# A change to a kernel

A Trainium2 kernel in raw Bass. Each change is traced through the code before it is run; then its result is given, and at the end why.

## The inputs

The reference program's inputs, by name, type and shape:

~~~text
L0_attn_hidden_states: float32 [8, 512, 128]
L0_attn_Wq: float32 [128, 128]
L0_attn_bq: float32 [128]
L0_attn_Wk: float32 [128, 128]
L0_attn_bk: float32 [128]
L0_attn_Wv: float32 [128, 128]
L0_attn_bv: float32 [128]
L0_attn_Wo: float32 [384, 128]
L0_attn_bo: float32 [128]
L0_attn_Wg: float32 [128, 3]
L0_attn_bg: float32 [3]
L0_attn_Wc: float32 [512, 128]
L0_attn_bc: float32 [128]
L0_attn_Ws: float32 [128, 1]
L0_attn_bs: float32 [1]
L0_ffn_Wq: float32 [1024, 128]
L0_ffn_keys: float32 [8, 32, 2, 64]
L0_ffn_W_down: float32 [8192, 128]
L0_ffn_W_up: float32 [8192, 128]
~~~

## The kernel

This version passes the check below. Parts that the changes do not touch are left out, as marked.

~~~python
from contextlib import ExitStack
import concourse.bass as bass
from concourse import mybir
from concourse.alu_op_type import AluOpType as ALU
F32 = mybir.dt.float32
BF16 = mybir.dt.bfloat16
ACT = mybir.ActivationFunctionType
AX_X = mybir.AxisListType.X
P = 128
RATIO = 4
SELECT_K = 64
WINDOW = 32
STEP_W = WINDOW // 2
N_HEADS = 16
COMP, SEL, WIN = range(3)
HEADS = 8
# ... lines 17 to 21 left out
PAIRS = [(5, 0), (6, 0), (7, 0), (0, 7), (0, 6), (0, 5), (0, 4), (0, 3), (0, 2), (0, 1), (2, 0),
# ... lines 23 to 26 left out
CANDS = len(PAIRS)
THIRDS = CANDS - 1 - 2 * SLOTS
TWO = 2 * CANDS
# ... lines 30 to 39 left out
    for at, (i, j) in enumerate(PAIRS):
# ... lines 41 to 54 left out
def program(nc, x, wq, bq, wk, bk, wv, bv, wo, bo, wg, bg, wc, bc, ws, bs,
            ffn_wq, ffn_keys, ffn_down, ffn_up, out):
    B, L, D = x.shape
    assert D == P and L % P == 0 and B % 2 == 0
    TB = L // P
    TILES = B * TB
    BLOCKS = L // RATIO
    WPT = P // WINDOW
    WKEYS = STEP_W * (WPT - 1) + WINDOW
    WTOK = STEP_W * WPT * (TB - 1) + WKEYS
    CS = BLOCKS + SELECT_K
    LAST = 2
    SCALE = float((D // N_HEADS) ** -0.5)
# ... lines 68 to 70 left out
    with ctx:
# ... lines 72 to 75 left out
        def sem(name):
            return ctx.enter_context(nc.semaphore(name))
# ... lines 78 to 81 left out
        c_bank = bank("c_bank")
        f_bank = bank("f_bank")
        t_bank = bank("t_bank")
# ... lines 85 to 95 left out
        bq_sb, bqs_sb, bk_sb, bv_sb, bc_sb = (sb(n, [P, 1]) for n in ("bq_sb", "bqs_sb", "bk_sb", "bv_sb", "bc_sb"))
# ... lines 97 to 109 left out
        order = sb("order", [P, HEADS, CANDS], BF16)
# ... lines 111 to 113 left out
        x_sb = sb("x_sb", [P, TILES, D])
# ... lines 115 to 119 left out
        geluT = sb("geluT", [TWO, TILES * P])
# ... lines 121 to 136 left out
        kw, vw = (sb(n, [P, WTOK]) for n in ("kw", "vw"))
        xsel = sb("xsel", [SELECT_K, D])
        csT = sb("csT", [P, CS])
        qcs, kcs, vcs = (sb(n, [P, CS]) for n in ("qcs", "kcs", "vcs"))
# ... lines 141 to 153 left out
        s_norm = [sb(f"s_norm{i}", [P, TB, D]) for i in range(2)]
        top = [sb(f"top{i}", [P, VECS, TOPK]) for i in range(2)]
        rest = sb("rest", [P, VECS, KEYS])
        topT = sb("topT", [P, 2 * P])
        gap = [sb(f"gap{i}", [P, HEADS, CANDS]) for i in range(3)]
        slot_gap = sb("slot_gap", [P, HEADS, SLOTS])
        last8 = [sb(f"last8_{i}", [P, HEADS, 8]) for i in range(2)]
        past = sb("past", [P, HEADS, CANDS])
        side = sb("side", [P, HEADS, CANDS], BF16)
        key = sb("key", [P, HEADS, CANDS], BF16)
# ... lines 164 to 167 left out
        drop = sb("drop", [P, HEADS, CANDS])
        den = [sb(f"den{i}", [P, HEADS]) for i in range(2)]
        rden = [sb(f"rden{i}", [P, HEADS]) for i in range(2)]
        prob = [sb(f"prob{i}", [P, HEADS, CANDS]) for i in range(2)]
        wgt = [sb(f"wgt{i}", [P, HEADS, CANDS]) for i in range(2)]
        c_sb = sb("c_sb", [TWO, L])
        actT = sb("actT", [TWO, L])
        tanh_f = sb("tanh_f", [P, TB, D])
        tanh1_f = sb("tanh1_f", [P, TB, D])
        half_f = sb("half_f", [P, TB, D])
        y1 = sb("y1", [P, TB, D])
        y3 = sb("y3", [P, TB, D])
        y_sb = sb("y_sb", [P, TB, D])
# ... lines 181 to 186 left out
        keysT_ready, keysT_out, fold_ready, sim_w_done, expert_of_done, experts_ready, experts_in = (
            sem(n) for n in ("keysT_ready", "keysT_out", "fold_ready", "sim_w_done", "expert_of_done", "experts_ready",
                             "experts_in"))
        gaps_step, gaps_of_done = sem("gaps_step"), sem("gaps_of_done")
        stats1, mean1, norm1_ready, xn_done = (
            sem("stats1"), sem("mean1"), sem("norm1_ready"), [sem("xn_done_even"), sem("xn_done_odd")])
        pool_step = sem("pool_step")
        xt_full, xt_out, side_full, side_out = (sem(n) for n in ("xt_full", "xt_out", "side_full", "side_out"))
        zw_done, z_ready, z_done, gate_ready = (sem(n) for n in ("zw_done", "z_ready", "z_done", "gate_ready"))
        unit_full, unit_out = sem("unit_full"), sem("unit_out")
        sim_ready, sim_top8, sim_used, top_done = sem("sim_ready"), sem("sim_top8"), sem("sim_used"), sem("top_done")
        topT_ready, topT_out, gap_ready, gap_out = (sem(n) for n in ("topT_ready", "topT_out", "gap_ready", "gap_out"))
        slot_gap_done, last8_done, past_done, side_done = (
            sem(n) for n in ("slot_gap_done", "last8_done", "past_done", "side_done"))
        key_done, slot_key_done, key8_done, over_done = (
# ... lines 202 to 209 stand in the diff
            sem(n) for n in ("sel_step", "rank_out", "rankT_ready", "rankT_out", "pick_done"))
        gate_exp, gate_step, gate_sig, gate_inv = (sem(n) for n in ("gate_exp", "gate_step", "gate_sig", "gate_inv"))
        s_ready, max_done, p_exp, rinv_done, rgate_done, p_scaled = (
            sem(n) for n in ("s_ready", "max_done", "p_exp", "rinv_done", "rgate_done", "p_scaled"))
        out_ready, sums2, mean2, squares2, norm2_step, norm2_ready, s_done = (
            sem(n) for n in ("out_ready", "sums2", "mean2", "squares2", "norm2_step", "norm2_ready", "s_done"))
        y_step, y_free, y_done, y_stored = sem("y_step"), sem("y_free"), sem("y_done"), sem("y_stored")
# ... lines 217 to 227 left out
        out_v = out.rearrange("b (t p) d -> p (b t) d", p=P)
# ... lines 229 to 233 left out
        WINDOWS = stage(0, 1, 5)
        SELECTED = stage(1, 3, 6)
        SCORED = stage(1, 3, 6)
        VALUES = stage(2, 3, 6)
        EXPS = stage(2, 4, 7)
        OUT = stage(3, 5, 8)
        MOMENTS = stage(4, 5, 8)
# ... lines 241 to 243 left out
        def _(sp):
# ... lines 245 to 253 left out
            for dst, src in ((wq_sb, wq), (wk_sb, wk), (wv_sb, wv)):
                sp.dma_start(dst[:, :], src[:, :]).then_inc(w_late, 16)
            for dst, src in ((bq_sb, bq), (bk_sb, bk), (bv_sb, bv), (bc_sb, bc)):
                sp.dma_start(dst[:, :], src.rearrange("(n a) -> n a", a=1)).then_inc(w_late, 16)
            sp.dma_start(wc_sb[:, :, :], wc.rearrange("(r p) n -> p r n", p=P)).then_inc(w_late, 16)
            sp.dma_start(wo_sb[:, :, :], wo.rearrange("(r p) n -> p r n", p=P)).then_inc(w_late, 16)
            for j in range(TB):
                sp.dma_start(vww[WKEYS:WKEYS + 1, j, :], bo.rearrange("(a n) -> a n", a=1)).then_inc(w_late, 16)
            sp.wait_ge(consts, CONSTS)
            sp.dma_start(pT_win[WKEYS:WKEYS + 1, :, :], ones_row[:, :].rearrange("a (t p) -> a t p", t=TB)
                         ).then_inc(w_late, 16)
            def store_y(b):
# ... lines 266 to 275 stand in the diff
            sp.dma_start(out_v[:, TILES - LAST:TILES, :], y_sb[:, TB - LAST:TB, :]).then_inc(y_stored, 16)
            sp.wait_ge(y_stored, 16 * (B + 1))
        @block.gpsimd
        def _(pool):
            steps = [0]
            def step(ins):
# ... lines 282 to 303 left out
            for g, (b0, b1) in enumerate(NORM_GROUPS):
# ... lines 305 to 314 left out
                for b in range(b0, b1):
                    if b in POOL_NORMS:
                        for t in range(TB * b, TB * b + TB):
                            last = nc.gpsimd.tensor_scalar(xn_all[:, t, :], x_sb[:, t, :], rstd1[:, t:t + 1],
                                                           nmr1[:, t:t + 1], ALU.mult, ALU.add)
                        last.then_inc(xn_done[b % 2], 1)
            def past_of(n):
                pool.wait_ge(last8_done, n + 1)
                if n >= 1:
                    pool.wait_ge(side_done, n)
# ... lines 325 to 330 stand in the diff
                    pool.wait_ge(out_by_done, n)
                nc.gpsimd.tensor_tensor(over[:, :, :], key[:, :, :],
                                        key8[:, :, 7:8].to_broadcast([P, HEADS, CANDS]),
                                        ALU.subtract).then_inc(over_done, 1)
            def drop_of(n):
                pool.wait_ge(out_by_done, n + 1)
                if n >= 1:
                    pool.wait_ge(den_done, n)
                nc.gpsimd.tensor_tensor(drop[:, :, :], gap[n % 3][:, :, :], out_by[:, :, :],
                                        ALU.add).then_inc(drop_done, 1)
            def weigh(n):
                d = n % 2
                pool.wait_ge(rden_done, n + 1)
                if n >= 2:
                    pool.wait_ge(c_ready, n - 1)
                nc.gpsimd.tensor_tensor(wgt[d][:, :, :], prob[d][:, :, :],
                                        rden[d][:, :].unsqueeze(2).to_broadcast([P, HEADS, CANDS]),
                                        ALU.mult).then_inc(wgt_done, 1)
# ... lines 349 to 385 left out
            def norm2(b):
                pool.wait_ge(squares2, b + 1)
                nc.gpsimd.tensor_scalar(var2[:, :], sq2[:, :], 1.0 / D, 4e-6, ALU.mult, ALU.add).then_inc(norm2_step, 1)
                pool.wait_ge(norm2_step, 2 * b + 1)
                nc.gpsimd.tensor_tensor(rstd2[:, :], var2[:, :], neg_half[:, 0:TB], ALU.pow).then_inc(norm2_step, 1)
                pool.wait_ge(norm2_step, 2 * b + 2)
                nc.gpsimd.tensor_tensor(nmr2[:, :], nmean2[:, :], rstd2[:, :], ALU.mult).then_inc(norm2_ready, 1)
            def gate_silu(b):
                pool.wait_ge(f_out, b + 1)
                if b >= 1:
                    pool.wait_ge(y_step, 2 * b)
                nc.gpsimd.tensor_tensor(y1[:, :, :], tanh1_f[:, :, :], half_f[:, :, :], ALU.mult).then_inc(y_step, 1)
            def gate_attention(b):
                pool.wait_ge(y_step, 2 * b + 1)
                pool.wait_ge(s_done, b + 1)
                if b >= 1:
                    pool.wait_ge(y_done, b)
                nc.gpsimd.tensor_tensor(y3[:, :, :], y1[:, :, :], s_norm[b % 2][:, :, :],
                                        ALU.mult).then_inc(y_step, 1)
            def add_input(b):
                pool.wait_ge(y_step, 2 * b + 2)
                pool.wait_ge(y_free, b + 1)
                nc.gpsimd.tensor_tensor(y_sb[:, :, :], y3[:, :, :], x_sb[:, bass.ts(b, TB), :],
# ... lines 409 to 420 stand in the diff
                if n >= 1:
                    past_of(n - 1)
# ... lines 423 to 425 left out
                    normalise_gates()
                if n in MOMENTS:
# ... lines 428 to 447 stand in the diff
            for half in range(2):
                act.dma_start(fwq_sb[half * DKEY:(half + 1) * DKEY, :, :],
                              ffn_wq[bass.ts(half, HEADS * DKEY), :].rearrange("(h c) d -> c h d", h=HEADS)
# ... lines 451 to 464 left out
            for b in range(B):
                act.wait_ge(xt_full, b + 1)
                nc.scalar.activation(xT_all[:, bass.ts(b, L)], scratch[b % 2][:, :], ACT.Copy).then_inc(xt_out, 1)
                if b == 0:
                    act.wait_ge(consts, 1)
                    act.wait_ge(zw_in, 16 * ZW_DMAS)
                    for r in range(B):
                        last = nc.scalar.activation(zw_rows[:, r, :, r], zw_sb[:, :], ACT.Copy)
# ... lines 473 to 485 stand in the diff
                                     ACT.Gelu).then_inc(side_out, 1)
            act.wait_ge(w_late, 16 * LATE_DMAS)
            nc.scalar.activation(bqs_sb[:, :], bq_sb[:, :], ACT.Copy, scale=SCALE).then_inc(bqs_done, 1)
            act.wait_ge(bqs_done, 1)
            act.wait_ge(gate_ready, 1)
# ... lines 491 to 505 stand in the diff
                    act.wait_ge(key_done, n)
                nc.scalar.activation(side[:, :, :], past[:, :, :], ACT.Sign).then_inc(side_done, 1)
            def out_by_of(n):
                act.wait_ge(over_done, n + 1)
                if n >= 1:
                    act.wait_ge(drop_done, n)
                nc.scalar.activation(out_by[:, :, :], over[:, :, :], ACT.Relu, scale=OUT_SCALE).then_inc(out_by_done, 1)
            def exps(n):
                d = n % 2
                act.wait_ge(drop_done, n + 1)
                if n >= 2:
                    act.wait_ge(wgt_done, n - 1)
                    act.wait_ge(rden_done, n - 1)
                for h in range(HEADS):
# ... lines 520 to 525 stand in the diff
                    src = scratch[k % 2][0:dst.shape[0], cols:cols + dst.shape[1]]
                    if bias is None:
                        last = nc.scalar.activation(dst, src, ACT.Copy)
                    else:
                        last = nc.scalar.activation(dst, src, ACT.Identity, bias=bias[:, 0:1], scale=scale)
                last.then_inc(unit_out, 1)
            def row_sums(b):
                act.wait_ge(out_ready, b + 1)
                for j in range(TB):
                    last = nc.scalar.activation(spare[:, 0, j, :], out_bank[:, bass.ts(j, D)], ACT.Identity,
                                                accum_out=sum2[:, j:j + 1])
                last.then_inc(sums2, 1)
            def row_squares(b):
                act.wait_ge(sums2, b + 1)
                nc.scalar.activation(nmean2[:, :], sum2[:, :], ACT.Copy, scale=-1.0 / D).then_inc(mean2, 1)
                act.wait_ge(mean2, b + 1)
                for j in range(TB):
                    last = nc.scalar.activation(spare[:, 1, j, :], out_bank[:, bass.ts(j, D)], ACT.Square,
                                                bias=nmean2[:, j:j + 1], accum_out=sq2[:, j:j + 1])
                last.then_inc(squares2, 1)
            def norm_attention(b):
# ... lines 547 to 552 left out
                last.then_inc(s_done, 1)
            def weights_out(b):
                act.wait_ge(c_ready, TB * b + TB)
                if b >= 1:
                    act.wait_ge(act_done, b)
                nc.scalar.activation(c_sb[:, :], c_bank[0:TWO, :], ACT.Copy).then_inc(c_out, 1)
            def silu_parts(b):
                act.wait_ge(f_ready, b + 1)
                if b >= 1:
# ... lines 562 to 584 stand in the diff
            def attention_exps(b):
                act.wait_ge(max_done, b + 1)
                for g in range(TB):
                    nc.scalar.activation(p_win[:, g, :], s_bank[:, bass.ts(g, WKEYS)], ACT.Exp,
# ... lines 589 to 591 left out
                nc.scalar.activation(p_cs[0:SELECT_K, BLOCKS:CS],
                                     s_bank[0:SELECT_K, TB * WKEYS + BLOCKS:TB * WKEYS + CS], ACT.Exp,
                                     bias=nmax[0:SELECT_K, TB + 1:TB + 2],
                                     accum_out=rsum[0:SELECT_K, TB + 1:TB + 2]).then_inc(p_exp, 1)
            def take_probs(b):
# ... lines 597 to 664 stand in the diff
            def stats_of(src, st, mv, counter, before, done):
                for j in range(TB):
# ... lines 667 to 710 left out
            def invert_sums(n):
                d = n % 2
                dve.wait_ge(den_done, n + 1)
                if n >= 2:
                    dve.wait_ge(wgt_done, n - 1)
                nc.vector.reciprocal(rden[d][:, :], den[d][:, :]).then_inc(rden_done, 1)
# ... lines 717 to 725 left out
            def strike_8(n, q):
# ... lines 727 to 737 left out
            def next_8(n, h):
                dve.wait_ge(sim_used, 2 * n + 1 + h)
                for v in range(h * HALF_V, (h + 1) * HALF_V):
                    last = nc.vector.max(top[n % 2][:, v, 8:16], rest[:, v, :])
                last.then_inc(top_done, 1)
            def gaps_of_pairs(n):
                dve.wait_ge(gap_out, n + 1)
                if n >= 1:
                    dve.wait_ge(last8_done, n)
                first = t_bank[:, 0:HEADS * CANDS].rearrange("p (h c) -> p h c", c=CANDS)[:, :, 0:SLOTS]
                nc.vector.tensor_tensor(slot_gap[:, :, :], first, gap[n % 3][:, :, SLOTS:2 * SLOTS],
                                        ALU.min).then_inc(slot_gap_done, 1)
            def gaps_of_thirds(n):
                dve.wait_ge(slot_gap_done, 2 * n + 1)
                nc.vector.tensor_tensor(slot_gap[:, :, 0:THIRDS], slot_gap[:, :, 0:THIRDS],
                                        gap[n % 3][:, :, 2 * SLOTS:CANDS - 1], ALU.min).then_inc(slot_gap_done, 1)
            def last_gaps(n):
                dve.wait_ge(slot_gap_done, 2 * n + 2)
                if n >= 2:
                    dve.wait_ge(past_done, n - 1)
# ... lines 758 to 771 stand in the diff
                                        ALU.min).then_inc(slot_key_done, 1)
            def keys_of_thirds(n):
                dve.wait_ge(slot_key_done, 2 * n + 1)
                nc.vector.tensor_tensor(slot_key[:, :, 0:THIRDS], slot_key[:, :, 0:THIRDS],
# ... lines 776 to 781 stand in the diff
            def chain(n_done, ins):
                ins.then_inc(sel_step, 1)
                dve.wait_ge(sel_step, n_done)
            def select_tokens(n):
                d = n % 2
                dve.wait_ge(sim_ready, n + 1)
                dve.wait_ge(topT_ready, n - 1)
# ... lines 789 to 792 left out
                for r in range(SELECT_K // 8):
# ... lines 794 to 798 left out
                    last = nc.vector.max(top[d][:, 2 * r + 1, 0:8], sim_bank[d][:, bass.ts(2 * r + 1, KEYS)])
                    if 2 * (r + 1) % HALF_V == 0:
                        last.then_inc(sim_top8, 1)
# ... lines 802 to 812 stand in the diff
                nc.vector.reciprocal(gsig[:, :, :], gexp1[:, :, :]).then_inc(gate_sig, 1)
            def invert_gate_sums():
                dve.wait_ge(gate_step, 4)
                nc.vector.reciprocal(gnorm[:, :], gsum[:, :]).then_inc(gate_inv, 1)
# ... lines 817 to 820 left out
            def inverse_row_sums(b):
                dve.wait_ge(p_exp, b + 1)
                nc.vector.reciprocal(rinv[:, :], rsum[:, :]).then_inc(rinv_done, 1)
# ... lines 824 to 826 left out
            def maxima(b):
# ... lines 828 to 832 left out
                nc.vector.tensor_reduce(nmax[0:SELECT_K, TB + 1:TB + 2],
                                        s_bank[0:SELECT_K, TB * WKEYS + BLOCKS:TB * WKEYS + CS], AX_X, ALU.max,
                                        negate=True).then_inc(max_done, 1)
            def turn(n):
# ... lines 837 to 870 stand in the diff
                    invert_gate_sums()
                if b >= 1 and j == 0:
                    pick_matrix(b)
                if n in EXPS:
# ... lines 875 to 902 stand in the diff
            dve.wait_ge(key8_done, n + 1)
# ... lines 904 to 941 stand in the diff
            last_finish(1, 2)
        @block.tensor
        def _(pe):
# ... lines 945 to 978 left out
            def scores(n):
                pe.wait_ge(xt_out, n // TB + 1)
                if n >= 2:
                    pe.wait_ge(sim_used, 2 * n - 2)
                mm(sim_bank[n % 2][:, :], xT_all[:, bass.ts(n, P)], sim_w[:, :],
                   start=True, stop=True).then_inc(sim_ready, 1)
            def top_columns(n):
                pe.wait_ge(top_done, 2 * n + 2)
                if n >= 1:
                    pe.wait_ge(slot_gap_done, 2 * n - 1)
                for k in range(2):
                    last = nc.tensor.transpose(
                        t_bank[:, bass.ts(k, P)],
                        top[n % 2][:, bass.ts(k, HALF_V), :].rearrange("p v r -> p (v r)"), ident[:, :])
                last.then_inc(topT_ready, 1)
            def pair_gaps(n):
                pe.wait_ge(topT_out, n + 1)
                for k in range(2):
                    last = mm(t_bank[:, bass.ts(k, HALF_H * CANDS)], topT[:, bass.ts(k, P)],
                              gaps_of[:, :, :].rearrange("p h c -> p (h c)"), start=True, stop=True)
                last.then_inc(gap_ready, 1)
# ... lines 1000 to 1032 left out
            def project_selected(b):
# ... lines 1034 to 1072 left out
            def attention_out(b):
# ... lines 1074 to 1089 left out
                        mm(o, pT_cs[0:SELECT_K, 1, :], vwc[0:SELECT_K, 1, :], start=False, stop=False)
                    last = mm(o, pT_win[:, j, :], vww[:, j, :], start=False, stop=True)
# ... lines 1092 to 1098 stand in the diff
                    pair_gaps(n - 1)
                if n in OUT:
                    attention_out(OUT[n])
                if n in WINDOWS:
                    project_windows(WINDOWS[n])
                if n == 1:
                    pe.wait_ge(rank_out, 1)
# ... lines 1106 to 1115 stand in the diff
                    values_out(VALUES[n])
                if b >= 1 and j == 3:
# ... lines 1118 to 1126 left out
            for b in range(B):
                last = logits(b)
                if b == 0:
                    scores(1)
# ... lines 1131 to 1136 stand in the diff
                mm(c_bank[:, 0:TWO], down_sb[:, k, :], expert_of[:, k, :], start=(k == 0), stop=(k == 1))
            for k in range(2):
                mm(c_bank[:, P:P + CANDS], part_id[:, k, :], expert_of[:, k, 0:CANDS], start=(k == 0), stop=(k == 1))
            for k in range(2):
# ... lines 1141 to 1148 stand in the diff
                    for t in range(TB):
                        last = nc.tensor.transpose(z_bank[:, bass.ts(t, 4 * B)], z_sb[:, bass.ts(t, P)],
# ... lines 1151 to 1182 left out
~~~

## The check

Each version is built for the chip and then run in the instruction-level simulator with its race detector on. The run must end, and the outputs must be finite and agree with the reference within bounds. A version can fail by a data race, a semaphore race, a deadlock, NaN or inf, wrong values, a read of memory that it has not written, or a refusal by the build. The simulator fills memory that was never written with NaN and refuses most reads of bytes that still belong to an earlier tile.

## Change 1, to the kernel above

~~~diff
--- before.py
+++ after.py
@@ -202,8 +202,10 @@
             sem(n) for n in ("key_done", "slot_key_done", "key8_done", "over_done"))
         out_by_done, drop_done, den_done, rden_done = (
             sem(n) for n in ("out_by_done", "drop_done", "den_done", "rden_done"))
-        last_kept, last_prob, last_wgt, last_act, last_step, last_done = (
-            sem(n) for n in ("last_kept", "last_prob", "last_wgt", "last_act", "last_step", "last_done"))
+        last_past, last_key, last_kept, last_prob, last_den, last_wgt, last_act = (
+            sem(n) for n in ("last_past", "last_key", "last_kept", "last_prob", "last_den", "last_wgt", "last_act"))
+        late_step, late_done, last_step, last_done = (
+            sem(n) for n in ("late_step", "late_done", "last_step", "last_done"))
         wgt_done, c_ready, c_out = (sem(n) for n in ("wgt_done", "c_ready", "c_out"))
         act_done, f_ready, tanh_done, f_out = sem("act_done"), sem("f_ready"), sem("tanh_done"), sem("f_out")
         sel_step, rank_out, rankT_ready, rankT_out, pick_done = (
@@ -266,10 +268,14 @@
                 sp.wait_ge(y_done, b + 1)
                 sp.dma_start(out_v[:, bass.ts(b, TB), :], y_sb[:, :, :]).then_inc(y_stored, 16)
             sp.sem_inc(y_free, 1)
-            for b in range(B - 1):
+            for b in range(B - 2):
                 store_y(b)
                 sp.wait_ge(y_stored, 16 * (b + 1))
                 sp.sem_inc(y_free, 1)
+            sp.wait_ge(late_done, 1)
+            sp.dma_start(out_v[:, bass.ts(B - 2, TB), :], y_sb[:, :, :]).then_inc(y_stored, 16)
+            sp.wait_ge(y_stored, 16 * (B - 1))
+            sp.sem_inc(y_free, 1)
             sp.wait_ge(last_done, 1)
             sp.dma_start(out_v[:, TILES - TB:TILES - LAST, :], y_sb[:, 0:TB - LAST, :]).then_inc(y_stored, 16)
             sp.wait_ge(last_done, 2)
@@ -325,6 +331,13 @@
                 nc.gpsimd.tensor_tensor(past[:, :, :], gap[n % 3][:, :, :],
                                         last8[n % 2][:, :, 7:8].to_broadcast([P, HEADS, CANDS]),
                                         ALU.subtract).then_inc(past_done, 1)
+            def keys_of(n):
+                pool.wait_ge(side_done, n + 1)
+                pool.wait_ge(experts_in, 1)
+                if n >= 1:
+                    pool.wait_ge(over_done, n)
+                    pool.wait_ge(slot_key_done, 2 * n)
+                nc.gpsimd.tensor_tensor(key[:, :, :], side[:, :, :], order[:, :, :], ALU.add).then_inc(key_done, 1)
             def over_of(n):
                 pool.wait_ge(key8_done, n + 1)
                 if n >= 1:
@@ -409,12 +422,16 @@
                                         ALU.add).then_inc(y_done, 1)
             def turn(n):
                 b, j = divmod(n, TB)
-                if n >= 3:
-                    weigh(n - 3)
+                if n >= 2:
+                    keys_of(n - 2)
                 if b >= 1 and j == 3:
                     gelu_times_weights(b - 1)
                 if b >= 2 and j == 2:
-                    gate_attention(b - 2)
+                    gate_silu(b - 2)
+                if b >= 3 and j == 0:
+                    add_input(b - 3)
+                if n >= 3:
+                    weigh(n - 3)
                 if n >= 2:
                     over_of(n - 2)
                     drop_of(n - 2)
@@ -428,20 +445,17 @@
                     norm2(MOMENTS[n])
                 if n in EXPS:
                     scale_probs(EXPS[n])
-                if b >= 2 and j == 1:
-                    gate_silu(b - 2)
                 if b >= 2 and j == 3:
-                    add_input(b - 2)
+                    gate_attention(b - 2)
             for n in range(TILES):
                 turn(n)
+            add_input(B - 3)
+            keys_of(TILES - 2)
+            norm2(B - 1)
+            over_of(TILES - 2)
             weigh(TILES - 3)
-            gate_silu(B - 2)
-            over_of(TILES - 2)
-            gate_attention(B - 2)
             drop_of(TILES - 2)
-            norm2(B - 1)
             weigh(TILES - 2)
-            add_input(B - 2)
         @block.scalar
         def _(act):
             act.dma_start(keys_sb[:, :, :], ffn_keys.rearrange("(t h) k s c -> (h k) t (s c)", t=2)).then_inc(keys_in, 16)
@@ -473,13 +487,24 @@
                     last.then_inc(zw_done, 1)
                 if b + 2 in ACT_NORMS:
                     norm_rows(b + 2)
+            def take_topT(n):
+                act.wait_ge(topT_ready, n + 1)
+                nc.scalar.activation(topT[:, :], t_bank[:, 0:2 * P], ACT.Copy).then_inc(topT_out, 1)
+            def take_gaps(n):
+                act.wait_ge(gap_ready, n + 1)
+                if n >= 3:
+                    act.wait_ge(drop_done, n - 2)
+                nc.scalar.activation(gap[n % 3][:, :, :].rearrange("p h c -> p (h c)"), t_bank[:, 0:HEADS * CANDS],
+                                     ACT.Copy).then_inc(gap_out, 1)
             act.wait_ge(z_ready, 1)
             nc.scalar.activation(z_sb[:, :], z_bank[0:4 * B, :], ACT.Identity, bias=bz_sb[:, 0:1]).then_inc(z_done, 1)
+            take_topT(0)
             act.wait_ge(experts_ready, 1)
             nc.scalar.activation(downT[:, :], c_bank[:, 0:TWO], ACT.Copy)
             nc.scalar.activation(order[:, :, :], c_bank[:, P:P + CANDS].unsqueeze(1).to_broadcast([P, HEADS, CANDS]),
                                  ACT.Copy, scale=1.0 / (TOPK * TOPK))
             nc.scalar.activation(up_sb[:, :], c_bank[0:TWO, 2 * P:3 * P], ACT.Copy).then_inc(experts_in, 1)
+            take_gaps(0)
             for b in range(B):
                 act.wait_ge(side_full, b + 1)
                 nc.scalar.activation(geluT[:, bass.ts(b, L)], side_bank[b % 2][0:TWO, :],
@@ -491,15 +516,6 @@
             nc.scalar.activation(gexp[:, :, :, :],
                                  z_bank[:, 0:4 * TILES].rearrange("p (t g b) -> p g t b", g=4, b=B)[:, 1:4, :, :],
                                  ACT.Exp, scale=-1.0).then_inc(gate_exp, 1)
-            def take_topT(n):
-                act.wait_ge(topT_ready, n + 1)
-                nc.scalar.activation(topT[:, :], t_bank[:, 0:2 * P], ACT.Copy).then_inc(topT_out, 1)
-            def take_gaps(n):
-                act.wait_ge(gap_ready, n + 1)
-                if n >= 3:
-                    act.wait_ge(drop_done, n - 2)
-                nc.scalar.activation(gap[n % 3][:, :, :].rearrange("p h c -> p (h c)"), t_bank[:, 0:HEADS * CANDS],
-                                     ACT.Copy).then_inc(gap_out, 1)
             def side_of(n):
                 act.wait_ge(past_done, n + 1)
                 if n >= 1:
@@ -520,6 +536,13 @@
                     last = nc.scalar.activation(prob[d][:, h, :], drop[:, h, :], ACT.Exp, scale=-1.0,
                                                 accum_out=den[d][:, h:h + 1])
                 last.then_inc(den_done, 1)
+            def last_exps(n):
+                if n < TILES - 1:
+                    act.wait_ge(drop_done, n + 1)
+                else:
+                    act.wait_ge(last_kept, 2)
+                act.wait_ge(wgt_done, n - 1)
+                nc.scalar.activation(prob[n % 2][:, :, :], drop[:, :, :], ACT.Exp, scale=-1.0).then_inc(last_prob, 1)
             def unit(b, k, outs):
                 act.wait_ge(unit_full, m_unit(b, k) + 1)
                 for dst, cols, bias, scale in outs:
@@ -562,23 +585,28 @@
                     act.wait_ge(y_step, 2 * b - 1)
                 f_v = f_bank[:, :].rearrange("p (t d) -> p t d", t=TB)
                 nc.scalar.activation(tanh_f[:, :, :], f_v, ACT.Tanh, scale=0.5).then_inc(tanh_done, 1)
-                nc.scalar.activation(half_f[:, :, :], f_v, ACT.Copy, scale=0.5)
+                half = nc.scalar.activation(half_f[:, :, :], f_v, ACT.Copy, scale=0.5)
+                if b == B - 2:
+                    half.then_inc(f_out, 1)
+                    return
                 act.wait_ge(tanh_done, b + 1)
                 nc.scalar.activation(tanh1_f[:, :, :], tanh_f[:, :, :], ACT.Identity, bias=1.0).then_inc(f_out, 1)
             def last_silu(k):
                 act.wait_ge(f_ready, B + k)
                 t = slice(LAST * k, LAST * k + LAST)
                 if k == 0:
-                    act.wait_ge(y_step, 2 * B - 3)
+                    act.wait_ge(late_step, 1)
                 f_v = (last_f if k else f_bank)[:, :].rearrange("p (t d) -> p t d", t=TB)[:, t, :]
                 nc.scalar.activation(tanh_f[:, t, :], f_v, ACT.Tanh, scale=0.5)
                 nc.scalar.activation(half_f[:, t, :], f_v, ACT.Copy, scale=0.5).then_inc(f_out, 1)
-            def take_queries(b):
+            def take_windows(b):
                 act.wait_ge(unit_full, m_unit(b, U_QW) + 1)
                 overlap = bass.AP(scratch[U_QW % 2], 0, [[512, P], [STEP_W, L // WINDOW], [1, WINDOW]])
                 nc.scalar.activation(qw[:, :].rearrange("p (w t) -> p w t", t=WINDOW), overlap, ACT.Identity,
                                      bias=bqs_sb[:, 0:1], scale=SCALE).then_inc(unit_out, 1)
                 unit(b, U_KW, [(kw[:, :], 0, bk_sb, 1.0)])
+                unit(b, U_VW, [(vw[:, :], 0, bv_sb, 1.0)])
+                unit(b, U_COMP, [(csT[:, 0:BLOCKS], 0, bc_sb, 1.0)])
             def take_values(b):
                 unit(b, U_VWW, [(vww[0:WKEYS, :, :].rearrange("p t d -> p (t d)"), 0, None, 1.0)])
                 unit(b, U_VWC, [(vwc[:, :, :].rearrange("p t d -> p (t d)"), 0, None, 1.0)])
@@ -597,68 +625,67 @@
                 unit(b, U_PTW, [(pT_win[0:WKEYS, :, :].rearrange("p t q -> p (t q)"), 0, None, 1.0)])
                 unit(b, U_PTC, [(pT_cs[:, 0, :], 0, None, 1.0),
                                 (pT_cs[0:SELECT_K, 1, 0:SELECT_K], P, None, 1.0)])
-            def take_selected(b):
-                unit(b, U_SEL, [(xsel[:, :], 0, None, 1.0)])
-                unit(b, U_SELT, [(csT[:, BLOCKS:CS], 0, None, 1.0)])
-                unit(b, U_QK, [(qcs[:, :], 0, bqs_sb, SCALE), (kcs[:, :], CS, bk_sb, 1.0)])
             def turn(n):
                 b, j = divmod(n, TB)
-                if n >= 1:
+                if n >= 2:
                     take_topT(n - 1)
+                if b >= 1 and j == 3:
+                    weights_out(b - 1)
+                if n >= 3:
+                    side_of(n - 2)
+                if n >= 2:
+                    take_gaps(n - 1)
+                if n in SELECTED:
+                    unit(SELECTED[n], U_SEL, [(xsel[:, :], 0, None, 1.0)])
+                if n >= 3:
+                    exps(n - 3)
+                if n in SELECTED:
+                    unit(SELECTED[n], U_SELT, [(csT[:, BLOCKS:CS], 0, None, 1.0)])
                 if n in OUT:
                     take_probs(OUT[n])
                 if n in NORMED:
                     norm_attention(NORMED[n])
-                if b >= 1 and j == 3:
-                    weights_out(b - 1)
+                if n in MOMENTS and n not in OUT:
+                    row_sums(MOMENTS[n])
+                if n in EXPS:
+                    attention_exps(EXPS[n])
+                if n >= 2:
+                    out_by_of(n - 2)
+                if n in SELECTED:
+                    unit(SELECTED[n], U_QK, [(qcs[:, :], 0, bqs_sb, SCALE), (kcs[:, :], CS, bk_sb, 1.0)])
+                    unit(SELECTED[n], U_V, [(vcs[:, :], 0, bv_sb, 1.0)])
+                if n in VALUES:
+                    take_values(VALUES[n])
                 if n in MOMENTS:
-                    row_sums(MOMENTS[n])
-                if n in VALUES and n not in SELECTED:
-                    take_values(VALUES[n])
-                if n >= 1:
-                    take_gaps(n - 1)
-                if n in MOMENTS:
+                    if n in OUT:
+                        row_sums(MOMENTS[n])
                     row_squares(MOMENTS[n])
                 if n in WINDOWS:
-                    take_queries(WINDOWS[n])
-                if n in SELECTED:
-                    take_selected(SELECTED[n])
-                if n in EXPS:
-                    attention_exps(EXPS[n])
-                if n >= 2:
-                    out_by_of(n - 2)
-                if n in WINDOWS:
-                    unit(WINDOWS[n], U_VW, [(vw[:, :], 0, bv_sb, 1.0)])
-                    unit(WINDOWS[n], U_COMP, [(csT[:, 0:BLOCKS], 0, bc_sb, 1.0)])
-                if n in SELECTED:
-                    unit(SELECTED[n], U_V, [(vcs[:, :], 0, bv_sb, 1.0)])
-                if n in VALUES and n in SELECTED:
-                    take_values(VALUES[n])
+                    take_windows(WINDOWS[n])
                 if b >= 2 and j == 1:
                     silu_parts(b - 2)
-                if n >= 2:
-                    exps(n - 2)
-                if n >= 1:
-                    side_of(n - 1)
                 if n == 1:
+                    side_of(0)
                     act.wait_ge(rankT_ready, 1)
                     nc.scalar.activation(rankT[:, :, :], f_bank[:, 0:TILES].rearrange("p (t b) -> p t b", b=B),
                                          ACT.Copy).then_inc(rankT_out, 1)
             for n in range(TILES):
                 turn(n)
+            row_sums(B - 1)
             take_topT(TILES - 1)
-            row_sums(B - 1)
+            side_of(TILES - 2)
             take_gaps(TILES - 1)
+            row_squares(B - 1)
+            last_exps(TILES - 3)
+            act.wait_ge(last_past, 1)
+            act.wait_ge(key_done, TILES - 1)
+            nc.scalar.activation(side[:, :, :], past[:, :, :], ACT.Sign).then_inc(last_past, 1)
             silu_parts(B - 2)
             out_by_of(TILES - 2)
-            row_squares(B - 1)
-            side_of(TILES - 1)
-            exps(TILES - 2)
             norm_attention(B - 1)
+            last_exps(TILES - 2)
+            last_exps(TILES - 1)
             last_silu(0)
-            act.wait_ge(last_kept, 2)
-            act.wait_ge(wgt_done, TILES - 2)
-            nc.scalar.activation(prob[1][:, :, :], drop[:, :, :], ACT.Exp, scale=-1.0).then_inc(last_prob, 1)
             last_silu(1)
         @block.vector
         def _(dve):
@@ -758,14 +785,11 @@
                 for h in range(HEADS):
                     last = nc.vector.max(last8[n % 2][:, h, :], slot_gap[:, h, :])
                 last.then_inc(last8_done, 1)
-            def keys_of(n):
-                dve.wait_ge(side_done, n + 1)
-                dve.wait_ge(experts_in, 1)
-                if n >= 1:
-                    dve.wait_ge(over_done, n)
-                nc.vector.tensor_tensor(key[:, :, :], side[:, :, :], order[:, :, :], ALU.add).then_inc(key_done, 1)
             def keys_of_pairs(n):
-                dve.wait_ge(key_done, n + 1)
+                if n < TILES - 1:
+                    dve.wait_ge(key_done, n + 1)
+                else:
+                    dve.wait_ge(last_key, 1)
                 if n >= 1:
                     dve.wait_ge(key8_done, n)
                 nc.vector.tensor_tensor(slot_key[:, :, :], key[:, :, 0:SLOTS], key[:, :, SLOTS:2 * SLOTS],
@@ -776,6 +800,8 @@
                                         key[:, :, 2 * SLOTS:CANDS - 1], ALU.min).then_inc(slot_key_done, 1)
             def last_keys(n):
                 dve.wait_ge(slot_key_done, 2 * n + 2)
+                if n >= 1:
+                    dve.wait_ge(over_done, n)
                 for h in range(HEADS):
                     last = nc.vector.max(key8[:, h, :], slot_key[:, h, :])
                 last.then_inc(key8_done, 1)
@@ -802,11 +828,13 @@
                     k += 2
                     dve.wait_ge(sel_step, k)
                     src, dst = dst, (sel_b if dst is sel_a else sel_a)
+                gaps_of_pairs(0)
                 k += 1
                 chain(k, nc.vector.tensor_scalar(sel_mask[:, :], src[:, :], NO_SCORE, None, ALU.is_equal))
                 k += 1
                 chain(k, nc.vector.tensor_tensor_scan(sel_cnt[:, :], sel_mask[:, :], zero_row[0:B, :], 0.0,
                                                       ALU.add, ALU.add))
+                gaps_of_thirds(0)
                 nc.vector.tensor_tensor(sel_rank[:, :], sel_cnt[:, :], sel_mask[:, :], ALU.mult).then_inc(rank_out, 1)
             def invert_gates():
                 dve.wait_ge(gate_step, 1)
@@ -837,34 +865,33 @@
                 b, j = divmod(n, TB)
                 if n != 2:
                     first_8(n)
+                strike_8(n, 0)
+                strike_8(n, 1)
+                if n >= 2:
+                    keys_of_pairs(n - 2)
                 if n in EXPS:
                     maxima(EXPS[n])
-                if n >= 3:
-                    invert_sums(n - 3)
-                if n >= 2:
-                    keys_of(n - 2)
-                strike_8(n, 0)
-                if n >= 2:
-                    keys_of_pairs(n - 2)
-                strike_8(n, 1)
-                if n >= 2:
-                    keys_of_thirds(n - 2)
                 if n == 2:
                     first_pick()
                 strike_8(n, 2)
                 if n >= 2:
+                    keys_of_thirds(n - 2)
+                strike_8(n, 3)
+                if n >= 2:
                     last_keys(n - 2)
-                if n >= 1:
+                if n >= 3:
+                    invert_sums(n - 3)
+                if n >= 2:
                     gaps_of_pairs(n - 1)
-                strike_8(n, 3)
-                if n >= 1:
+                next_8(n, 0)
+                if n >= 2:
                     gaps_of_thirds(n - 1)
-                next_8(n, 0)
-                if n >= 1:
+                next_8(n, 1)
+                if n >= 2:
                     last_gaps(n - 1)
-                next_8(n, 1)
                 if n == 1:
                     select_tokens(2)
+                    last_gaps(0)
                 if n == 2:
                     invert_gates()
                 if n == 3:
@@ -875,28 +902,62 @@
                     inverse_row_sums(EXPS[n])
             for n in range(TILES):
                 turn(n)
-            invert_sums(TILES - 3)
-            keys_of(TILES - 2)
-            keys_of_pairs(TILES - 2)
-            keys_of_thirds(TILES - 2)
-            last_keys(TILES - 2)
-            gaps_of_pairs(TILES - 1)
-            gaps_of_thirds(TILES - 1)
-            last_gaps(TILES - 1)
             n, d, b = TILES - 1, (TILES - 1) % 2, B - 1
+            def last_sums(m):
+                dve.wait_ge(last_prob, m - (TILES - 3) + 1)
+                if m >= 2:
+                    dve.wait_ge(rden_done, m - 1)
+                nc.vector.tensor_reduce(den[m % 2][:, :], prob[m % 2][:, :, :], AX_X, ALU.add).then_inc(last_den, 1)
+                dve.wait_ge(last_den, m - (TILES - 3) + 1)
+                dve.wait_ge(wgt_done, m - 1)
+                nc.vector.reciprocal(rden[m % 2][:, :], den[m % 2][:, :]).then_inc(rden_done, 1)
+            def last_gelu(k, source, at, signal):
+                tiles = slice((LAST * k) * P, (LAST * k + LAST) * P)
+                nc.vector.tensor_tensor(actT[:, tiles], geluT[:, bass.ds(b * L + LAST * k * P, LAST * P)],
+                                        source[0:TWO, at:at + LAST * P], ALU.mult).then_inc(signal, 1)
+            def late_finish():
+                dve.wait_ge(f_out, B - 1)
+                dve.wait_ge(y_step, 2 * (B - 2))
+                nc.vector.scalar_tensor_tensor(y1[:, :, :], tanh_f[:, :, :], 1.0, half_f[:, :, :],
+                                               ALU.add, ALU.mult).then_inc(late_step, 1)
+                dve.wait_ge(late_step, 1)
+                dve.wait_ge(s_done, B - 1)
+                dve.wait_ge(y_done, B - 2)
+                nc.vector.tensor_tensor(y3[:, :, :], y1[:, :, :], s_norm[(B - 2) % 2][:, :, :],
+                                        ALU.mult).then_inc(late_step, 1)
+                dve.wait_ge(late_step, 2)
+                dve.wait_ge(y_free, B - 1)
+                nc.vector.tensor_tensor(y_sb[:, :, :], y3[:, :, :], x_sb[:, bass.ts(B - 2, TB), :],
+                                        ALU.add).then_inc(late_done, 1)
+            def last_finish(k, step):
+                t = slice(LAST * k, LAST * k + LAST)
+                dve.wait_ge(f_out, B + k)
+                dve.wait_ge(late_done, 1)
+                nc.vector.scalar_tensor_tensor(y1[:, t, :], tanh_f[:, t, :], 1.0, half_f[:, t, :],
+                                               ALU.add, ALU.mult).then_inc(last_step, 1)
+                dve.wait_ge(last_step, step + 1)
+                dve.wait_ge(s_done, b + 1)
+                nc.vector.tensor_tensor(y3[:, t, :], y1[:, t, :], s_norm[b % 2][:, t, :], ALU.mult).then_inc(last_step, 1)
+                dve.wait_ge(last_step, step + 2)
+                dve.wait_ge(y_free, B)
+                nc.vector.tensor_tensor(y_sb[:, t, :], y3[:, t, :],
+                                        x_sb[:, TB * b + LAST * k:TB * b + LAST * (k + 1), :],
+                                        ALU.add).then_inc(last_done, 1)
+            gaps_of_pairs(n)
+            gaps_of_thirds(n)
+            last_gaps(n)
             dve.wait_ge(last8_done, n + 1)
             dve.wait_ge(side_done, n)
             nc.vector.tensor_tensor(past[:, :, :], gap[n % 3][:, :, :],
                                     last8[d][:, :, 7:8].to_broadcast([P, HEADS, CANDS]),
-                                    ALU.subtract).then_inc(past_done, 1)
-            def last_gelu(k, source, at, signal):
-                tiles = slice((LAST * k) * P, (LAST * k + LAST) * P)
-                nc.vector.tensor_tensor(actT[:, tiles], geluT[:, bass.ds(b * L + LAST * k * P, LAST * P)],
-                                        source[0:TWO, at:at + LAST * P], ALU.mult).then_inc(signal, 1)
-            dve.wait_ge(c_ready, TILES - LAST)
-            dve.wait_ge(f_ready, B - 1)
-            last_gelu(0, c_bank, 0, act_done)
-            keys_of(n)
+                                    ALU.subtract).then_inc(last_past, 1)
+            keys_of_pairs(n - 1)
+            keys_of_thirds(n - 1)
+            last_keys(n - 1)
+            last_sums(n - 2)
+            dve.wait_ge(last_past, 2)
+            dve.wait_ge(over_done, n)
+            nc.vector.tensor_tensor(key[:, :, :], side[:, :, :], order[:, :, :], ALU.add).then_inc(last_key, 1)
             keys_of_pairs(n)
             keys_of_thirds(n)
             last_keys(n)
@@ -904,38 +965,23 @@
             dve.wait_ge(out_by_done, n)
             nc.vector.tensor_tensor(over[:, :, :], key[:, :, :], key8[:, :, 7:8].to_broadcast([P, HEADS, CANDS]),
                                     ALU.is_gt).then_inc(last_kept, 1)
-            invert_sums(n - 1)
             dve.wait_ge(last_kept, 1)
-            dve.wait_ge(den_done, n)
+            dve.wait_ge(last_prob, 2)
             nc.vector.scalar_tensor_tensor(drop[:, :, :].rearrange("p h c -> p (h c)"),
                                            over[:, :, :].rearrange("p h c -> p (h c)"), OUT_SCALE,
                                            gap[n % 3][:, :, :].rearrange("p h c -> p (h c)"),
                                            ALU.mult, ALU.add).then_inc(last_kept, 1)
-            def last_finish(k, step):
-                t = slice(LAST * k, LAST * k + LAST)
-                dve.wait_ge(f_out, B + k)
-                if k == 0:
-                    dve.wait_ge(y_step, 2 * B - 2)
-                nc.vector.scalar_tensor_tensor(y1[:, t, :], tanh_f[:, t, :], 1.0, half_f[:, t, :],
-                                               ALU.add, ALU.mult).then_inc(last_step, 1)
-                dve.wait_ge(last_step, step + 1)
-                dve.wait_ge(s_done, b + 1)
-                if k == 0:
-                    dve.wait_ge(y_done, B - 1)
-                nc.vector.tensor_tensor(y3[:, t, :], y1[:, t, :], s_norm[b % 2][:, t, :], ALU.mult).then_inc(last_step, 1)
-                dve.wait_ge(last_step, step + 2)
-                dve.wait_ge(y_free, B)
-                nc.vector.tensor_tensor(y_sb[:, t, :], y3[:, t, :],
-                                        x_sb[:, TB * b + LAST * k:TB * b + LAST * (k + 1), :],
-                                        ALU.add).then_inc(last_done, 1)
-            dve.wait_ge(last_prob, 1)
-            nc.vector.tensor_reduce(den[d][:, :], prob[d][:, :, :], AX_X, ALU.add).then_inc(den_done, 1)
-            invert_sums(n)
+            last_sums(n - 1)
+            dve.wait_ge(c_ready, TILES - LAST)
+            dve.wait_ge(f_ready, B - 1)
+            last_gelu(0, c_bank, 0, act_done)
+            last_sums(n)
             dve.wait_ge(rden_done, n + 1)
             dve.wait_ge(c_ready, n - 1)
             nc.vector.tensor_tensor(wgt[d][:, :, :], prob[d][:, :, :],
                                     rden[d][:, :].unsqueeze(2).to_broadcast([P, HEADS, CANDS]),
                                     ALU.mult).then_inc(last_wgt, 1)
+            late_finish()
             last_finish(0, 0)
             dve.wait_ge(c_ready, TILES)
             last_gelu(1, last_c, 0, last_act)
@@ -1092,7 +1138,7 @@
                 last.then_inc(out_ready, 1)
             def turn(n):
                 b, j = divmod(n, TB)
-                if n >= 1:
+                if n >= 2:
                     top_columns(n - 1)
                     if n + 1 < TILES:
                         scores(n + 1)
@@ -1106,10 +1152,10 @@
                     for t in range(TB):
                         last = nc.tensor.transpose(f_bank[:, bass.ts(t, B)], sel_rank[:, bass.ts(t, P)], ident[0:B, 0:B])
                     last.then_inc(rankT_ready, 1)
+                if n in SELECTED:
+                    project_selected(SELECTED[n])
                 if n >= 3:
                     expert_weights(n - 3)
-                if n in SELECTED:
-                    project_selected(SELECTED[n])
                 if n in SCORED:
                     attention_scores(SCORED[n])
                 if n in VALUES:
@@ -1131,6 +1177,8 @@
                 if b + 2 < B:
                     transpose_rows(b + 2)
             last.then_inc(z_ready, 1)
+            scores(2)
+            top_columns(0)
             pe.wait_ge(down_in, 16 * DOWN_DMAS)
             pe.wait_ge(expert_of_done, 1)
             for k in range(2):
@@ -1141,8 +1189,9 @@
                 last = mm(c_bank[0:TWO, 2 * P:3 * P], expert_of[:, k, :], wup_sb[:, k, :],
                           start=(k == 0), stop=(k == 1))
             last.then_inc(experts_ready, 1)
+            pe.wait_ge(gaps_of_done, 1)
+            pair_gaps(0)
             pe.wait_ge(experts_in, 1)
-            pe.wait_ge(gaps_of_done, 1)
             for b in range(B):
                 if b == 1:
                     pe.wait_ge(z_done, 1)
~~~

### Trace

1. Inventory, in diff order.
 - Semaphores: adds `last_past`, `last_key`, `last_den`, `late_step`, `late_done`.
 - SP: the loop stops at B-2; block B-2 is stored after `late_done`.
 - Pool `keys_of`: writes `key`, reads `side`, `order`.
 - Pool `turn` and tail: `keys_of`, `gate_silu`, `gate_attention`, `add_input`, `weigh` move; the tail ends with `over_of(TILES - 2)`, `weigh(TILES - 3)`, `drop_of(TILES - 2)`, `weigh(TILES - 2)`.
 - ACT start: `take_topT(0)` and `take_gaps(0)` move forward (`topT`, `t_bank`, `gap[0]`).
 - ACT `last_exps`: writes `prob` whole and counts `last_prob`.
 - ACT `silu_parts`, `last_silu`, `take_windows`: `tanh_f`, `half_f`, `f_out`, unit order.
 - ACT `turn`: `side_of(n - 2)`, `exps(n - 3)`; the tail uses three `last_exps`.
 - DVE: `keys_of` leaves; `keys_of_pairs(n)` waits on `last_key` for the last tile; `last_keys` waits on `over_done`.
 - DVE `select_tokens`, `turn`, tail: tile 0's gaps, `last_sums`, `late_finish`, `last_finish`.
 - PE: `scores(2)`, `top_columns(0)`, `pair_gaps(0)` early; `project_selected` before `expert_weights`.

2. Start of the pipeline: does the early tile 0 path close a cycle? PE issues `scores(2)`, which waits `sim_used` 2, then `top_columns(0)`, which waits `top_done` 2. Both come from DVE turn 0, whose printed calls at n=0 need only tile 0's scores. ACT's `take_topT(0)` gives `topT_out` 1; `pair_gaps(0)` waits for it and gives `gap_ready` 1; `take_gaps(0)` gives `gap_out` 1. DVE turn 1 runs `select_tokens(2)`, needing `sim_ready` 3 and `topT_ready` 1, both supplied. Inside it `gaps_of_pairs(0)` needs `gap_out` 1. `last_gaps(0)` then gives `last8_done` 1, Pool's `past_of(0)` runs in turn 1, and ACT's `side_of(0)` in turn 1 finds `past_done` 1. No cycle shows. The writer of `expert_of` and the source of `gaps_of_done` are left out.

3. `t_bank` and `topT` reuse. `top_columns(1)` waits `slot_gap_done` 1. That increment follows `dve.wait_ge(gap_out, 1)`, so both ACT's and DVE's reads of the gaps in `t_bank` are complete. `topT` is rewritten after `topT_ready`, carried by a transpose issued after `pair_gaps(0)`; the Trainium skill's TensorE page says matmuls complete in program order, so the earlier read of `topT` is over.

4. The moved `keys_of`. Operands are SBUF `side`, `order`, `key`, so Pool may touch them. It waits `side_done` n+1 and `experts_in` 1 for its inputs. Overwriting `key` needs DVE's pair and thirds reads (`slot_key_done` 2n, two increments per tile) and Pool's own `over_of(n-1)` (`over_done` n). The wait removed from DVE, `over_done`, protected `key8` as well; it returns as `dve.wait_ge(over_done, n)` in `last_keys`. Next `side_of(n)` waits `key_done` n. Closed on both buffers.

5. Middle trip, n=3. Pool: `keys_of(1)` needs `side_done` 2; ACT turn 3 issues `side_of(1)` early. `weigh(0)` needs `rden_done` 1; DVE turn 3 calls `invert_sums(0)` after `last_keys(1)`, which needs `over_done` 1 from turn 2. `invert_sums(0)` needs `den_done` 1, given by ACT's `exps(0)` in turn 3, which needs `drop_done` 1 from Pool turn 2. Then `over_of(1)` needs `key8_done` 2, and `drop_of(1)` needs `out_by_done` 2 and `den_done` 1. All are met without waiting on one another.

6. Now the same counters on the last trips. How far does `den_done` rise? The only printed increment left is in `exps`: `last.then_inc(den_done, 1)`, one per call. ACT's `turn` has `if n >= 3: exps(n - 3)`. With n from 0 to TILES-1 the calls are `exps(0)` to `exps(TILES-4)`, which makes TILES-3 increments. The old tail call `exps(TILES - 2)` is removed, and the old turn covered up to TILES-3. DVE's `nc.vector.tensor_reduce(...).then_inc(den_done, 1)` is removed as well. The replacements are `last_exps(TILES-3)`, `last_exps(TILES-2)`, `last_exps(TILES-1)`, which increment `last_prob`, and `last_sums`, which increments `last_den`. So `den_done` stops at TILES-3.

7. Who waits on it? `invert_sums(n - 3)` in DVE turn TILES-1 is `invert_sums(TILES-4)`, needing `den_done` TILES-3: met. Pool turn TILES-1 runs `drop_of(TILES-3)`, needing `den_done` TILES-3: met by `exps(TILES-4)`. Pool's tail runs `drop_of(TILES - 2)`. Its body is printed and no hunk touches it:
 `pool.wait_ge(out_by_done, n + 1)`
 `if n >= 1: pool.wait_ge(den_done, n)`
 With n = TILES-2 it needs `den_done` TILES-2, one more than ever arrives.

8. Could the missing count come from elsewhere? The `last_exps(TILES-3)` that takes over reading `drop` signals `last_prob` 1, and `last_sums` signals `last_den`; `drop_of` looks at neither. DVE and ACT tail hunks are printed, and no `den_done` remains in them. Every counter in these blocks is produced by its own function, and that of `den_done` is `exps`. The wait is unmeetable.

9. Consequence. Pool stays in `drop_of(TILES-2)`, so `drop_done` remains TILES-2. ACT's `last_exps(TILES-3)` passes (`drop_done` TILES-2), but `last_exps(TILES-2)` waits `drop_done` TILES-1 for ever. `last_prob` stays 1, so DVE stops at `dve.wait_ge(last_prob, 2)`. `late_finish` never runs, `late_done` stays 0, and SP never stores block B-2.

10. Does something break before that tail? Last-tile `past`: DVE waits `side_done` TILES-1, covered by ACT's tail `side_of(TILES-2)`; ACT waits `last_past` 1, writes `side` and raises it to 2, so the two increments are ordered. `prob[n % 2]` in `last_exps` is guarded by `wgt_done` n-1.

11. Output chain: `late_finish` waits `y_free` B-1 and SP gives 1 + (B-2) = B-1, so that count fits. `tanh_f` is rewritten by `last_silu(0)` after `late_step` 1. `y1` is taken after `y_step` 2(B-2), `y3` after `y_done` B-2. No race shows here.

12. Unit order: ACT takes SEL, SELT, QK, V around `exps` and `out_by_of`. PE's projection bodies are left out, so their interleaving cannot be confirmed; a mismatch would most likely also be a hang.

13. Weighing: the shortfall of `den_done` holds on every schedule, and no earlier data race was found. The forecast is that Pool waits for ever in its tail and the run stops as a deadlock.

Verdict before the run: it deadlocks (chance of passing: 3 in 100).

### Result

The version deadlocked.

~~~text
DeadlockException: Deadlock detected!
simulate(): machine quiescent with 7 timeline(s) still parked — deadlock:
  Core 0: PL is stuck at I-910 (TensorTensor, kernel.py:352): den_done (Sem154) is 29 and must be >= 30. Everything found on this core that adds to it has run; ACT I-2091 (Activation, kernel.py:536) is the last in program order.
  Core 0: PE is stuck at I-6524 (EventSemaphore, just before kernel.py:1067): act_done (Sem170) is 7 and must be >= 8. DVE I-5341 (TensorTensor, kernel.py:916) would add 1, but comes 6 instructions after I-5332, where DVE is stuck.
  Core 0: DVE is stuck at I-5332 (TensorScalarPtr, kernel.py:970): last_prob (Sem159) is 1 and must be >= 2. ACT I-2141 (Activation, kernel.py:545) would add 1, but comes 1 instruction after I-2140, where ACT is stuck; 1 more instruction would add to it.
  Core 0: ACT is stuck at I-2140 (EventSemaphore, just before kernel.py:545): drop_done (Sem153) is 30 and must be >= 31. PL I-910 (TensorTensor, kernel.py:352) would add 1, but PL is stuck at it.
  Core 0: SP is stuck at I-105 (DMACopy, kernel.py:276): late_done (Sem164) is 0 and must be >= 1. DVE I-5360 (TensorTensor, kernel.py:930) would add 1, but comes 18 instructions after I-5332, where DVE is stuck.
~~~

## Trying a fix

Steps 6 to 8 already found this fault: PL, stuck at I-910, wants `den_done` 30 in `drop_of(TILES - 2)`, and the count ends at 29. The read of `drop` that it must wait for is now `last_exps(TILES - 3)`, so that one call has to take `last_prob` 1 instead.

~~~diff
--- before.py
+++ after.py
@@ -349,5 +349,8 @@
                 pool.wait_ge(out_by_done, n + 1)
                 if n >= 1:
-                    pool.wait_ge(den_done, n)
+                    if n < TILES - 2:
+                        pool.wait_ge(den_done, n)
+                    else:
+                        pool.wait_ge(last_prob, 1)
                 nc.gpsimd.tensor_tensor(drop[:, :, :], gap[n % 3][:, :, :], out_by[:, :, :],
                                         ALU.add).then_inc(drop_done, 1)
~~~

`last_exps(TILES - 3)` needs only `drop_done` 30, which has arrived, and its `last_prob` 1 shows that `drop` has been read. The second increment needs `drop_done` 31, so it follows Pool's new wait. `last_prob` 2 and 3 then free DVE, `act_done` 8 frees PE, and `late_done` frees SP. The remaining risk is a later fault in the tail that the deadlock hid, mostly in left-out PE lines; the printed tail counts fit. Chance of passing: 88 in 100.

The patched version passed the check.

The patched version passed in the simulator, which confirms the cure and that no fault which the check finds hid behind the deadlock; it was not run on a chip. Pool waits for the Exp that reads `drop`, with no order beyond what that read needs, and nothing of the change is given up. Two corrections. The forecast's "needs only `drop_done` 30" is false, since `last_exps(TILES - 3)` also waits `wgt_done` 28. Its "has to take `last_prob` 1" is too strong: `weigh(TILES - 3)`, which Pool runs just before, already waits `rden_done` 30, and `last_sums` raises that only after its own wait for `last_prob` 1, so the new wait states an order that already holds.

## Why change 1 failed

The deciding rule is in the code: a wait is met only if its semaphore receives that many increments. Before the change `exps(n - 2)` reached tile 29 inside the loop, and its increment told Pool that `drop` had been read. On a chip the missing increment would leave the same wait unmet; the debugging page of the Trainium skill lists unsatisfiable semaphore waits as a cause of hangs (not run).

The trace in hindsight. The trace's forecast of a deadlock was right. Steps 6 and 7 decided it, and step 9's chain matches the parked engines that it names; PE, parked for `act_done` 8 behind DVE, is not in it. One sentence of step 8 is false: not every counter is produced by a single function, since `slot_gap_done` is raised by `gaps_of_pairs` and `gaps_of_thirds`, and `rden_done` by `invert_sums` and `last_sums`. For `den_done` the conclusion holds, because of the printed functions only `exps` still raises it. Step 2 left the source of `gaps_of_done` open, and step 12 the unit order, because those lines are left out. The patched version passed with only the wait in `drop_of` changed, so neither deadlocks in the simulator, and the races sought in steps 3, 4, 10 and 11 are not reported there.

To carry over. When the last trips of a loop are handed to a new function that signals a new semaphore, recount the old semaphore's increments and compare the total with every remaining wait on it, those on other engines in untouched functions included.
